# A change to a kernel

A Trainium2 kernel in Tile for eight cores. Each change is traced through the code before it is run; then its result is given, and at the end why.

## The inputs

From the reference program:

~~~python
kernel_name = 'mk_seq_postln_d1_jaxref_r8_343fdb'
_drawn_inputs = setup_float32
def setup_float32(seed: int=0):
    np.random.seed(seed)
    _w = jnp.asarray
    def _L0_attn_setup():
        import jax, jax.numpy as jnp
        import numpy as np
        NUM_HEADS = 16
        HIDDEN = 128
        HEAD_DIM = HIDDEN // NUM_HEADS
        B, L = (2, 256)
        key = jax.random.key(0)
        ks = jax.random.split(key, 5)
        scale = 1.0 / np.sqrt(HIDDEN)
        return {'x': jax.random.normal(ks[0], (B, L, HIDDEN), dtype=jnp.float32), 'Wq': jax.random.normal(ks[1], (HIDDEN, HIDDEN), dtype=jnp.float32) * scale, 'Wk': jax.random.normal(ks[2], (HIDDEN, HIDDEN), dtype=jnp.float32) * scale, 'Wv': jax.random.normal(ks[3], (HIDDEN, HIDDEN), dtype=jnp.float32) * scale, 'Wo': jax.random.normal(ks[4], (HIDDEN, HIDDEN), dtype=jnp.float32) * scale}
    _L0_attn_in = _L0_attn_setup()
    def _L0_ffn_setup():
        import jax, jax.numpy as jnp
        import numpy as np
        B, L, D = (2, 128, 128)
        HID, E, K = (256, 8, 2)
        key = jax.random.key(0)
        ks = jax.random.split(key, 4)
        std = 0.02
        return {'x': jax.random.normal(ks[0], (B, L, D), dtype=jnp.float32), 'router_scale': jnp.ones((D,), dtype=jnp.float32), 'router_w': jax.random.normal(ks[1], (D, E), dtype=jnp.float32) * std, 'gating_w': jax.random.normal(ks[2], (E, 2, HID, D), dtype=jnp.float32) * std, 'linear_w': jax.random.normal(ks[3], (E, HID, D), dtype=jnp.float32) * std, 'per_expert_scale': jnp.ones((E,), dtype=jnp.float32)}
    _L0_ffn_in = _L0_ffn_setup()
    _d = {'L0_attn_x': _L0_attn_in['x'], 'L0_attn_Wq': _L0_attn_in['Wq'], 'L0_attn_Wk': _L0_attn_in['Wk'], 'L0_attn_Wv': _L0_attn_in['Wv'], 'L0_attn_Wo': _L0_attn_in['Wo'], 'L0_ffn_router_scale': _L0_ffn_in['router_scale'], 'L0_ffn_router_w': _L0_ffn_in['router_w'], 'L0_ffn_gating_w': _L0_ffn_in['gating_w'], 'L0_ffn_linear_w': _L0_ffn_in['linear_w'], 'L0_ffn_per_expert_scale': _L0_ffn_in['per_expert_scale']}
    _x0 = _d['L0_attn_x']
    _d['L0_attn_x'] = jax.random.normal(jax.random.fold_in(jax.random.key(0), 1), (1, 2048, 128), dtype=_x0.dtype)
    del _x0
    return _d
def setup_float32(seed=0):
    import zlib
    import numpy as np
    out = dict(_drawn_inputs(seed))
    spreads = {'L0_ffn_router_scale': (1.0, 0.6), 'L0_ffn_per_expert_scale': (1.0, 0.6)}
    factors = {'L0_attn_Wq': 3.459,
     'L0_ffn_router_w': 8.0,
     'L0_ffn_gating_w': 8.0,
     'L0_ffn_linear_w': 8.0}
    for name, (base, spread) in spreads.items():
        noise = np.random.default_rng([zlib.crc32(name.encode()), seed]).standard_normal(out[name].shape)
        drawn = base * np.exp(spread * noise) if base else spread * noise
        out[name] = jnp.asarray(drawn.astype(out[name].dtype))
    for name, factor in factors.items():
        out[name] = (out[name] * factor).astype(out[name].dtype)
    return out
def setup_inputs():
    return {k: jnp.asarray(v).astype(jnp.bfloat16) for k, v in setup_float32(0).items()}
~~~

## The kernel

This version passes the check below.

~~~python
from contextlib import ExitStack
import numpy as np
import ml_dtypes
import concourse.bass as bass
import concourse.tile as tile
from concourse import mybir
from concourse.libnrt import (
    PhysicalAddress,
    get_dma_mask_from_physical,
    logical_to_physical_core_id,
)
BF = mybir.dt.bfloat16
F32 = mybir.dt.float32
F16 = mybir.dt.float16
SCALE = 0.125
ALU = mybir.AluOpType
ACT = mybir.ActivationFunctionType
N = 8
P = 128
E = 8
def input_shard_spec():
    return {"L0_attn_x": (None, ("core_a", "core_b", "hbm"), None)}
def chip_plan(arm):
    node = arm.node_id_4 & 1
    base = arm.logical - arm.logical % N
    me = arm.logical % N
    phys = [logical_to_physical_core_id(base + r, node, trn_type="TRN2") for r in range(N)]
    assert phys[me] % 8 == arm.pa.pnc
    return me, phys
def dst_of(ap, phys, sem):
    pa = PhysicalAddress.from_phys(phys)
    return bass.Dst(ap, rid=pa.rid, pnc=pa.pnc, write_sem=sem)
def bits(mask, n, taken):
    out = 0
    for e in range(16):
        if n and (mask >> e) & 1 and not (taken >> e) & 1:
            out |= 1 << e
            n -= 1
    assert n == 0
    return out
def spread_masks(me, phys):
    taken, masks = 0, {}
    far = [r for r in range(N) if get_dma_mask_from_physical(phys[me], phys[r]) != 0xFFFF]
    for r in far + [r for r in range(N) if r not in far]:
        m = bits(get_dma_mask_from_physical(phys[me], phys[r]), 2, taken)
        taken |= m
        masks[r] = m
    return masks
def const_table():
    i = np.arange(P)
    causal = (i[:, None] % 64 <= np.arange(64)[None, :]).astype(np.float32)
    block = (i[:, None] // 8 == np.arange(16)[None, :]).astype(np.float32)
    block = np.repeat(block[:, :, None], 9, axis=2).reshape(P, 144)
    hm = ((i[:, None] // 8) % 4 == np.arange(4)[None, :]).astype(np.float32)
    iota = np.tile(np.arange(8)[None, :], (P, 2)).astype(np.float32)
    pad = np.zeros((P, 28), np.float32)
    return np.concatenate([causal, block, hm, iota, pad], axis=1).astype(ml_dtypes.bfloat16)
def kernel(tc, ins, outs):
    body(tc, ins, outs)
def body(tc, ins, outs):
    nc = tc.nc
    x = ins["L0_attn_x"][0]
    out = outs[0][0]
    v, s, g, pe = nc.vector, nc.scalar, nc.gpsimd, nc.tensor
    eng = mybir.EngineType
    order = ExitStack()
    order.enter_context(tc.manual_schedule(engines={eng.PE, eng.Pool, eng.SP, eng.DVE, eng.Activation}))
    with (
        tc.tile_pool(name="sb", bufs=1) as sb,
        tc.tile_pool(name="wk", bufs=3) as wk,
        tc.tile_pool(name="pA", bufs=4, space=bass.MemoryType.PSUM) as pA,
        tc.tile_pool(name="pB", bufs=2, space=bass.MemoryType.PSUM) as pB,
        tc.tile_pool(name="pY", bufs=2, space=bass.MemoryType.PSUM) as pY,
    ):
        def bank(name, pool=pA):
            return pool.tile([P, 512], F32, tag="t", name=name)
        def bankh(name, pool=pB, dt=BF):
            return pool.tile([P, 1024], dt, tag="t", name=name)
        cst_d = nc.inline_tensor(const_table(), name="cst")
        cst = sb.tile([P, 256], BF, name="cst")
        xr = sb.tile([P, 2, P], BF, name="xr")
        wst = sb.tile([P, 4, P], BF, name="wst")
        gw = sb.tile([P, E, 2, 2, P], BF, name="gw")
        lw = sb.tile([P, E, 2, P], BF, name="lw")
        rw = sb.tile([P, E], BF, name="rw")
        rs = sb.tile([P, 1], BF, name="rs")
        pes = sb.tile([P, E], BF, name="pes")
        gsrc = ins["L0_ffn_gating_w"][:].rearrange("e t (p c) d -> p (e t) (c d)", c=2)
        lsrc = ins["L0_ffn_linear_w"][:].rearrange("e (p c) d -> p e (c d)", c=2)
        nc.sync.dma_start(out=xr[:].rearrange("p i d -> p (i d)"), in_=x.rearrange("(p i) d -> p (i d)", i=2))
        nc.scalar.dma_start(out=wst[:, 0, :], in_=ins["L0_attn_Wk"][:, :])
        nc.sync.dma_start(out=wst[:, 2, :], in_=ins["L0_attn_Wv"][:, :])
        nc.scalar.dma_start(out=wst[:, 1, :], in_=ins["L0_attn_Wq"][:, :])
        nc.sync.dma_start(out=cst[:], in_=cst_d[:, :])
        nc.sync.dma_start(out=wst[:, 3, :], in_=ins["L0_attn_Wo"][:, :])
        def load_gating(q):
            return nc.sync.dma_start(
                out=gw[:, 2 * q : 2 * q + 2].rearrange("p e t c d -> p (e t) (c d)"), in_=gsrc[:, 4 * q : 4 * q + 4]
            )
        def load_linear(q):
            return nc.sync.dma_start(
                out=lw[:, 4 * q : 4 * q + 4].rearrange("p e c d -> p e (c d)"), in_=lsrc[:, 4 * q : 4 * q + 4]
            )
        def behind(load, ins):
            tc.add_manual_dep(
                load.ins, ins.ins.name, mybir.DependencyInfo(mybir.DependencyClass.Sync, mybir.DependencyReason.DATA),
                reason="the exchange goes ahead of the later loads",
            )
        load_gating(0)
        load_gating(1)
        nc.sync.dma_start(out=rw[:], in_=ins["L0_ffn_router_w"][:, :])
        nc.sync.dma_start(out=rs[:], in_=ins["L0_ffn_router_scale"][:].unsqueeze(1))
        nc.sync.dma_start(out=pes[:], in_=ins["L0_ffn_per_expert_scale"][:].unsqueeze(0).to_broadcast([P, E]))
        load_gating(2)
        load_gating(3)
        causal, block, hmask = cst[:, 0:64], cst[:, 64:208], cst[:, 208:212]
        iota = cst[:, 212:228].rearrange("p (k e) -> p k e", k=2)
        ident = sb.tile([P, P], BF, name="ident")
        ident16 = sb.tile([P, P], F16, name="ident16")
        cenb = sb.tile([P, P], BF, name="cenb")
        cen = sb.tile([P, P], F32, name="cen")
        slots = sb.tile([P, N, 9], F32, name="slots")
        every = sb.tile([P, 2, 4, 256], BF, name="every")
        zero = sb.tile([2, 32], F16, name="zero")
        junk = sb.tile([2, N, 32], F16, name="junk")
        ones = sb.tile([1, P], BF, name="ones")
        one3 = sb.tile([3, P], BF, name="one3")
        epsc = sb.tile([3, 1], BF, name="epsc")
        parts, left = [], float(np.sqrt(np.float64(1e-5) * P))
        for _ in range(3):
            parts.append(float(np.asarray(left, ml_dtypes.bfloat16)))
            left -= parts[-1]
        onec = sb.tile([1, 256], BF, name="onec")
        vext = sb.tile([P, 2, 16, 9], F16, name="vext")
        nhalf = sb.tile([P, 1], F32, name="nhalf")
        neg1 = sb.tile([P, 1], F32, name="neg1")
        g.memset(ident[:], 1.0)
        g.affine_select(ident[:], ident[:], [[-1, P]], ALU.is_equal, 0.0, base=0, channel_multiplier=1)
        g.memset(slots[:], 0.0)
        g.memset(zero[:], 0.0)
        v.memset(onec[:], SCALE)
        v.memset(ones[:], 1.0)
        v.memset(every[:].rearrange("p i a d -> p (i a d)").bitcast(F32), 0.0)
        stack = ExitStack()
        cc = stack.enter_context(tc.collective(replica_groups=[list(range(N))], shared_outs=[slots[:], every[:], junk[:]], sems=3))
        v.memset(neg1[:], float(np.log(SCALE) - 1.0))
        v.tensor_copy(ident16[:], ident[:])
        v.tensor_scalar(cen[:], ident[:], -1.0 / P, None, op0=ALU.add)
        v.tensor_copy(cenb[:], cen[:])
        v.tensor_scalar(cen[:], cen[:], ((1.0 + 1e-6) * P) ** -0.5, None, op0=ALU.mult)
        v.memset(one3[:], 1.0)
        g.memset(vext[:, :, :, 8:9], 1.0)
        g.memset(nhalf[:], -0.5)
        g.memset(epsc[:], 0.0)
        for k in range(3):
            g.affine_select(epsc[:], epsc[:], [[0, 1]], ALU.not_equal, parts[k], base=-k, channel_multiplier=1)
        xT = sb.tile([P, 256], BF, name="xT")
        xTp = sb.tile([P, 2, P], BF, name="xTp")
        wT = sb.tile([P, 3, P], BF, name="wT")
        woT = sb.tile([P, P], F16, name="woT")
        pk = bank("pk")
        pv = bank("pv")
        pq = bank("pq")
        warm = bank("warm")
        def keep_warm(n):
            for _ in range(n):
                pe.matmul(warm[:, 0:128], lhsT=ident[:], rhs=ident[:], start=True, stop=True)
        pe.matmul(pk[:, 0:256], lhsT=ones[:], rhs=onec[:], start=True, stop=False)
        pe.matmul(pq[:, 0:256], lhsT=ones[:], rhs=onec[:], start=True, stop=False)
        keep_warm(11)
        pt = bankh("pt")
        pwk, pwv, pwq = bankh("pwk", pY), bankh("pwv", pY), bankh("pwq")
        for i in range(2):
            pe.transpose(pt[:, i * 128 : i * 128 + 128], xr[:, i, :], ident[:])
        v.tensor_copy(xT[:].rearrange("d (p i) -> d i p", i=2), pt[:, 0:256].rearrange("d (i p) -> d i p", i=2))
        keep_warm(1)
        pe.transpose(pwk[:, 0:128], wst[:, 0, :], ident[:])
        s.mul(wT[:, 0, :], pwk[:, 0:128], SCALE)
        pe.transpose(pwv[:, 0:128], wst[:, 2, :], ident[:])
        v.tensor_copy(wT[:, 2, :], pwv[:, 0:128])
        keep_warm(3)
        for i in range(2):
            pe.matmul(pk[:, i * 128 : i * 128 + 128], lhsT=xT[:, i * 128 : i * 128 + 128], rhs=wT[:, 0, :], start=False, stop=(i == 1))
        ek = wk.tile([P, 256], F32, name="ek")
        s.activation(ek[:], pk[:, 0:256], ACT.Exp, bias=neg1[:], scale=1.0 / SCALE)
        for i in range(2):
            pe.matmul(pv[:, i * 128 : i * 128 + 128], lhsT=xT[:, i * 128 : i * 128 + 128], rhs=wT[:, 2, :], start=True, stop=True)
        v.tensor_copy(vext[:, :, :, 0:8], pv[:, 0:256].rearrange("p (i h e) -> p i h e", i=2, e=8))
        pe.transpose(pwq[:, 0:128], wst[:, 1, :], ident[:])
        s.mul(wT[:, 1, :], pwq[:, 0:128], SCALE)
        phk = sb.tile([P, 2, P], F16, name="phk")
        v.scalar_tensor_tensor(phk[:].rearrange("p i d -> p (i d)"), ek[:], SCALE, pk[:, 0:256], op0=ALU.min, op1=ALU.max)
        keep_warm(5)
        pe.matmul(pq[:, 0:256], lhsT=wT[:, 1, :], rhs=xT[:], start=False, stop=True)
        pe.matmul(warm[:, 256:384], lhsT=wst[:, 3, :], rhs=cenb[:], start=True, stop=True)
        pst = bank("pst", pB)
        ve = vext[:].rearrange("p i h e -> p i (h e)")
        for i in range(2):
            pe.matmul(pst[:, 0:144], lhsT=phk[:, i, :], rhs=ve[:, i], start=(i == 0), stop=(i == 1))
        own = wk.tile([P, 16, 9], F32, name="own")
        mine = sb.tile([P, 9], F32, name="mine")
        v.tensor_tensor(own[:].rearrange("p h e -> p (h e)"), pst[:, 0:144], block, op=ALU.mult)
        eq = wk.tile([P, 256], F32, name="eq")
        s.activation(eq[:], pq[:, 0:256], ACT.Exp, bias=neg1[:], scale=1.0 / SCALE)
        qT = sb.tile([P, 256], F16, name="qT")
        v.scalar_tensor_tensor(qT[:], eq[:], SCALE, pq[:, 0:256], op0=ALU.min, op1=ALU.max)
        made_mine = v.tensor_reduce(mine[:], own[:].rearrange("p h e -> p e h"), mybir.AxisListType.X, ALU.add)
        behind(load_linear(0), made_mine)
        load_linear(1)
        rwf = sb.tile([P, E], F32, name="rwf")
        g.tensor_tensor(rwf[:], rw[:], rs[:].to_broadcast([P, E]), op=ALU.mult)
        for arm in tc.SwitchCoreId([mybir.EngineType.Pool], n=256):
            me, phys = chip_plan(arm)
            masks = spread_masks(me, phys)
            tr = []
            for r in range(N):
                m = masks[r]
                if r > me:
                    tr.append(bass.RemoteDMATransfer(dma_engine_mask=m, srcs=[mine[:]], dsts=[dst_of(slots[:, me, :], phys[r], cc.sems[0].sem)]))
                else:
                    tr.append(bass.RemoteDMATransfer(dma_engine_mask=m, srcs=[zero[:]], dsts=[dst_of(junk[:, me, :], phys[r], cc.sems[0].sem)]))
            cc.remote_dma_fused(tr)
        pkT = bankh("pkT", dt=F16)
        for i in range(2):
            pe.transpose(pkT[:, i * 128 : i * 128 + 128], phk[:, i, :], ident16[:])
        kT = sb.tile([P, 256], F16, name="kT")
        s.copy(kT[:], pkT[:, 0:256])
        s.copy(woT[:], warm[:, 256:384])
        qx = sb.tile([P, 4, 256], F16, name="qx")
        def spread_q(e, i):
            for j in range(4):
                e.tensor_scalar(qx[:, j, i * 128 : i * 128 + 128], qT[:, i * 128 : i * 128 + 128], hmask[:, j : j + 1], None, op0=ALU.mult)
        spread_q(v, 0)
        g.tensor_tensor(
            qx[:, :, 128:256], qT[:, 128:256].unsqueeze(1).to_broadcast([P, 4, P]),
            hmask.unsqueeze(2).to_broadcast([P, 4, P]), op=ALU.mult,
        )
        pre = sb.tile([P, 3, 144], F16, name="pre")
        pss = bank("pss", pB)
        def sum_states():
            for c, (i, n) in enumerate(((0, 64), (0, 128), (1, 64))):
                pe.matmul(pss[:, c * 144 : c * 144 + 144], lhsT=phk[0:n, i, :], rhs=ve[0:n, i], start=True, stop=True)
        def pre_states(lo, n):
            v.tensor_tensor(
                pre[:, lo : lo + n], pss[:, lo * 144 : (lo + n) * 144].rearrange("p (c f) -> p c f", c=n),
                block.unsqueeze(1).to_broadcast([P, n, 144]), op=ALU.mult,
            )
        class T:
            pass
        tl = [T(), T()]
        gT = sb.tile([P, E, 2, 2, P], BF, name="gT")
        pg = [None] * 4
        def turn_gating(k):
            pg[k] = bankh("pg", pY)
            for c in range(8):
                e = 2 * k + c // 4
                pe.transpose(pg[k][:, c * 128 : c * 128 + 128], gw[:, e, c % 4 // 2, c % 2, :], ident[:])
        def copy_gating(k):
            s.copy(gT[:, 2 * k : 2 * k + 2].rearrange("p e t c h -> p (e t c h)"), pg[k][:])
        def load_gelu():
            tiny = sb.tile([1, 1], F32, name="tiny")
            s.activation(tiny[:], gT[0:1, 5, 1, 1, 127:128], ACT.Gelu_apprx_tanh)
        rh = sb.tile([P, 2, E], BF, name="rh")
        wa = sb.tile([P, 2, E], BF, name="wa")
        pesh = sb.tile([P, E], F32, name="pesh")
        def router_weights():
            tl[0].pr = pr = bank("pr", pB)
            pe.matmul(pr[:, 0:8], lhsT=cen[:], rhs=rwf[:], start=True, stop=True)
        def split(dst, lo, k):
            pr = tl[0].pr[:, lo : lo + 8]
            if k == 0:
                v.tensor_copy(dst[:, 0, :], pr)
            else:
                v.tensor_tensor(dst[:, 1, :], pr, dst[:, 0, :], op=ALU.subtract)
        def router_weights2():
            pr = tl[0].pr
            for k in range(2):
                pe.matmul(pr[:, 16:24], lhsT=wst[:, 3, :], rhs=rh[:, k, :], start=(k == 0), stop=(k == 1))
        sm = sb.tile([P, 2, 16, 64], F16, name="sm")
        x1T = sb.tile([P, 2, P], F16, name="x1T")
        x1c = sb.tile([P, 2, E, P], F16, name="x1c")
        comb = sb.tile([P, 2, E], F16, name="comb")
        ps = {}
        wy = []
        def warm_y(n):
            if not wy:
                wy.append(bank("warm_y", pY))
            for _ in range(n):
                pe.matmul(wy[0][:, 0:128], lhsT=ident[:], rhs=ident[:], start=True, stop=True)
        def scores(i, q):
            p_ = ps[i, q] = bank("psc")
            for ch in range(2):
                t0 = i * 128 + ch * 64
                pe.matmul(
                    p_[64 * ch : 64 * ch + 64, 0:256],
                    lhsT=kT[32 * q : 32 * q + 32, t0 : t0 + 64], rhs=qx[32 * q : 32 * q + 32, :, t0 : t0 + 64],
                    start=True, stop=True, tile_position=(32 * q, 64 * ch),
                )
        def mask(i, q):
            p_ = ps[i, q]
            v.tensor_tensor(
                sm[:, i, 4 * q : 4 * q + 4, :], p_[:, 0:256].rearrange("p (j t) -> p j t", j=4),
                causal.unsqueeze(1).to_broadcast([P, 4, 64]), op=ALU.mult,
            )
        def inter(i):
            t = tl[i]
            t.po = bank("po")
            qt = qT[:, i * 128 : i * 128 + 128]
            pe.matmul(t.po[:, 0:144], lhsT=qt, rhs=ext[:], start=True, stop=False)
            if i == 1:
                pe.matmul(t.po[:, 0:144], lhsT=qt, rhs=pre[:, 1, :], start=False, stop=False)
            pe.matmul(
                t.po[64:128, 0:144], lhsT=qT[:, i * 128 + 64 : i * 128 + 128], rhs=pre[:, 2 * i, :],
                start=False, stop=False, tile_position=(0, 64),
            )
        def local(i, lo=0, hi=16):
            t = tl[i]
            for h in range(lo, hi):
                for ch in range(2):
                    a = 64 * ch
                    pe.matmul(
                        t.po[a : a + 64, h * 9 : h * 9 + 9], lhsT=sm[a : a + 64, i, h, :], rhs=vext[a : a + 64, i, h, :],
                        start=False, stop=(h == 15), tile_position=(a, a),
                    )
        def recip(i):
            t = tl[i]
            t.rec = wk.tile([P, 16], F32, name="rec")
            v.reciprocal(t.rec[:].unsqueeze(2), t.po[:, 0:144].rearrange("p (h e) -> p h e", e=9)[:, :, 8:9])
        def divide(i):
            t = tl[i]
            po3 = t.po[:, 0:144].rearrange("p (h e) -> p h e", e=9)
            t.o = wk.tile([P, P], F16, name="o_")
            v.scalar_tensor_tensor(
                t.o[:].rearrange("p (h e) -> p h e", e=8), t.rec[:].unsqueeze(2).to_broadcast([P, 16, 8]), 1e6 / (SCALE * SCALE),
                po3[:, :, 0:8], op0=ALU.min, op1=ALU.mult,
            )
        def turn(i):
            t = tl[i]
            t.poT = bankh("poT", dt=F16)
            pe.transpose(t.poT[:, 0:128], t.o[:], ident16[:])
        def turned(i):
            t = tl[i]
            t.oT = wk.tile([P, P], F16, name="oT")
            v.tensor_copy(t.oT[:].rearrange("d (two p) -> d p two", two=2), t.poT[:, 0:128].rearrange("d (p two) -> d p two", two=2))
        def resid_x(i):
            t = tl[i]
            t.ph = bank("ph")
            pe.matmul(t.ph[:, 0:128], lhsT=xTp[:, i, :], rhs=cenb[:], start=True, stop=False)
            pe.matmul(t.ph[:, 128:129], lhsT=one3[:], rhs=epsc[:], start=False, stop=False)
            for k in range(2):
                pe.matmul(t.ph[:, 136:144], lhsT=xTp[:, i, :], rhs=rh[:, k, :], start=False, stop=False)
        def resid_o(i):
            t = tl[i]
            pe.matmul(t.ph[:, 0:128], lhsT=t.oT[:], rhs=woT[:], start=False, stop=False)
            for k in range(2):
                pe.matmul(t.ph[:, 136:144], lhsT=t.oT[:], rhs=wa[:, k, :], start=False, stop=(k == 1))
        def norm1(i):
            t = tl[i]
            sq = wk.tile([P, P + 1], F32, name="sq")
            t.var = wk.tile([P, 1], F32, name="var")
            s.activation(sq[:], t.ph[:, 0:129], ACT.Square, scale=float(P) ** -0.5, accum_out=t.var[:])
            t.h = wk.tile([P, P], F16, name="h16")
            s.copy(t.h[:], t.ph[:, 0:128])
            t.r = wk.tile([P, 2], F32, name="rr")
            g.tensor_tensor(t.r[:, 0:1], t.var[:], nhalf[:], op=ALU.pow)
            e2 = 1e-11 / (1.0 + 1e-6)
            g.tensor_scalar(t.r[:, 1:2], t.var[:], e2 - 1e-5, e2, op0=ALU.add, op1=ALU.max)
            g.tensor_tensor(t.r[:, 1:2], t.r[:, 1:2], nhalf[:], op=ALU.pow)
        def logits(i):
            t = tl[i]
            t.lg = wk.tile([P, E], F32, name="lg")
            v.tensor_copy(t.lg[:], t.ph[:, 136:144])
            t.top = wk.tile([P, 8], F32, name="top")
            v.max(t.top[:], t.lg[:])
        def norm1b(i):
            t = tl[i]
            t.diag = wk.tile([P, P], F16, name="diag")
            v.tensor_scalar(t.diag[:], ident16[:], t.r[:, 0:1], None, op0=ALU.mult)
        def norm1c(i):
            t = tl[i]
            px = bank("px", pB)
            pe.matmul(px[:, 0:128], lhsT=t.h[:], rhs=t.diag[:], start=True, stop=True)
            s.copy(x1T[:, i, :], px[:, 0:128])
        def route(i):
            t = tl[i]
            ix = wk.tile([P, 8], mybir.dt.uint32, name="ix")
            v.max_index(ix[:], t.top[:], t.lg[:])
            t.ix = ix
            t.mid = wk.tile([P, 1], F32, name="mid")
            v.tensor_scalar(t.mid[:], t.top[:, 0:1], t.top[:, 1:2], -0.5, op0=ALU.add, op1=ALU.mult)
        def chosen(i):
            t = tl[i]
            eq2 = wk.tile([P, 2, E], F32, name="eq2")
            v.tensor_tensor(eq2[:], iota, t.ix[:, 0:2].unsqueeze(2).to_broadcast([P, 2, E]), op=ALU.is_equal)
            t.m = wk.tile([P, E], F32, name="m")
            v.tensor_tensor(t.m[:], eq2[:, 0, :], eq2[:, 1, :], op=ALU.add)
            v.tensor_tensor(t.m[:], t.m[:], pesh[:], op=ALU.mult)
        def route2(i):
            t = tl[i]
            bias = wk.tile([P, 1], F32, name="bias")
            v.tensor_tensor(bias[:], t.mid[:], t.r[:, 1:2], op=ALU.mult)
            t.th = wk.tile([P, E], F32, name="th")
            s.activation(t.th[:], t.lg[:], ACT.Tanh, bias=bias[:], scale=t.r[:, 1:2])
        def weights(i):
            t = tl[i]
            v.scalar_tensor_tensor(comb[:, i, :], t.th[:], 1.0, t.m[:], op0=ALU.add, op1=ALU.mult)
        pcs = {}
        def combine(i, b):
            pc = pcs[i, b] = bank("pc", pB)
            for k in range(4):
                pe.matmul(pc[:, k * 128 : k * 128 + 128], lhsT=comb[:, i, 4 * b + k : 4 * b + k + 1].to_broadcast([P, P]), rhs=ident16[:], start=True, stop=True)
        def combined(i, b):
            pc = pcs[i, b]
            x1b = x1T[:, i, :].unsqueeze(1).to_broadcast([P, 4, P])
            pc3 = pc[:].rearrange("p (k t) -> p k t", k=4)
            if i == 0:
                v.tensor_tensor(x1c[:, i, 4 * b : 4 * b + 4, :], pc3, x1b, op=ALU.mult)
            else:
                cb = wk.tile([P, 4, P], F16, name="cb")
                s.copy(cb[:], pc3)
                g.tensor_tensor(x1c[:, i, 4 * b : 4 * b + 4, :], cb[:], x1b, op=ALU.mult)
        ga = sb.tile([P, 2, 4, 512], BF, name="ga")
        def gate0(i, u):
            p0 = bank("p0")
            for k in range(4):
                pe.matmul(p0[:, k * 128 : k * 128 + 128], lhsT=gT[:, 2 * u + k // 2, 0, k % 2, :], rhs=x1T[:, i, :], start=True, stop=True)
            s.activation(ga[:, i, u, :], p0[:], ACT.Gelu_apprx_tanh)
        p1s, ats = {}, {}
        def gate1(i, u):
            p1 = bank("p1")
            for k in range(4):
                pe.matmul(p1[:, k * 128 : k * 128 + 128], lhsT=gT[:, 2 * u + k // 2, 1, k % 2, :], rhs=x1c[:, i, 2 * u + k // 2, :], start=True, stop=True)
            p1s[i, u] = p1
        def act(i, u):
            at = ats[i, u] = wk.tile([P, 512], BF, name="at")
            v.tensor_tensor(at[:], ga[:, i, u, :], p1s[i, u][:], op=ALU.mult)
        def lin(i, u):
            at = ats[i, u]
            if u == 0:
                tl[i].py = bank("py", pY)
                pe.matmul(tl[i].py[:, 0:128], lhsT=x1T[:, i, :], rhs=ident16[:], start=True, stop=False)
            for k in range(4):
                pe.matmul(tl[i].py[:, 0:128], lhsT=at[:, k * 128 : k * 128 + 128], rhs=lw[:, 2 * u + k // 2, k % 2, :], start=False, stop=(u == 3 and k == 3))
        y = sb.tile([P, 2, P], BF, name="y")
        def norm2(i):
            o = tl[i].py[:, 0:128]
            st = wk.tile([P, 6], F32, name="st")
            v.bn_stats(st[:], o)
            mv = wk.tile([P, 2], F32, name="mv")
            v.bn_aggr(mv[:], st[:])
            rr = wk.tile([P, 1], F32, name="rr2")
            v.tensor_scalar(rr[:], mv[:, 1:2], 1e-5, None, op0=ALU.add)
            g.tensor_tensor(rr[:], rr[:], nhalf[:], op=ALU.pow)
            v.tensor_scalar(y[:, i, :], o, mv[:, 0:1], rr[:], op0=ALU.subtract, op1=ALU.mult)
        def gather(i):
            sem = cc.sems[1 + i]
            for arm in tc.SwitchCoreId([mybir.EngineType.Pool], n=256):
                me, phys = chip_plan(arm)
                m = get_dma_mask_from_physical(phys[me], phys[0])
                tr = []
                for two, half in ((0, 0x0FF0), (1, 0xF00F)):
                    dst = every[64 * (me % 2) : 64 * (me % 2) + 64, i, me // 2, two * 128 : two * 128 + 128]
                    tr.append(bass.RemoteDMATransfer(dma_engine_mask=m & half, srcs=[y[64 * two : 64 * two + 64, i, :]], dsts=[dst_of(dst, phys[0], sem.sem)]))
                cc.remote_dma_fused(tr)
                if me == 0:
                    total = sum(get_dma_mask_from_physical(phys[r], phys[0]).bit_count() for r in range(N))
                    cc.wait_inc(sem, total, acquire=[every[:, i]])
        def store(i):
            dst = out.rearrange("(a b i p two) d -> b i p a (two d)", a=4, b=2, i=2, two=2)
            for b in range(2):
                (nc.sync if b == 0 else nc.scalar).dma_start(out=dst[b, i], in_=every[64 * b : 64 * b + 64, i])
        g.tensor_copy(xTp[:].rearrange("d i (two p) -> d i p two", two=2), xT[:].rearrange("d (i p two) -> d i p two", i=2, two=2))
        g.tensor_scalar(pesh[:], pes[:], 0.5, None, op0=ALU.mult)
        ext = sb.tile([P, 144], F16, name="ext")
        tot = sb.tile([P, 9], F32, name="tot")
        def collect():
            cc.wait_inc(cc.sems[0], 16, acquire=[slots[:], junk[:]])
            v.tensor_reduce(tot[:], slots[:].rearrange("p r e -> p e r"), mybir.AxisListType.X, ALU.add)
            pre_states(0, 1)
            v.tensor_tensor(
                ext[:].rearrange("p (h e) -> p h e", e=9), block.rearrange("p (h e) -> p h e", e=9),
                tot[:].unsqueeze(1).to_broadcast([P, 16, 9]), op=ALU.mult,
            )
        turn_gating(0)
        copy_gating(0)
        sum_states()
        router_weights()
        turn_gating(1)
        copy_gating(1)
        split(rh, 0, 0)
        split(rh, 0, 1)
        for q in range(4):
            scores(0, q)
        turn_gating(2)
        copy_gating(2)
        mask(0, 0)
        mask(0, 1)
        router_weights2()
        mask(0, 2)
        turn_gating(3)
        copy_gating(3)
        load_gelu()
        collect()
        mask(0, 3)
        inter(0)
        local(0, 0, 12)
        scores(1, 0)
        scores(1, 1)
        local(0, 12, 16)
        split(wa, 16, 0)
        split(wa, 16, 1)
        mask(1, 0)
        scores(1, 2)
        warm_y(8)
        recip(0)
        pre_states(1, 2)
        divide(0)
        mask(1, 1)
        turn(0)
        turned(0)
        resid_x(0)
        resid_o(0)
        norm1(0)
        mask(1, 2)
        scores(1, 3)
        inter(1)
        mask(1, 3)
        local(1)
        warm_y(8)
        logits(0)
        norm1b(0)
        recip(1)
        norm1c(0)
        divide(1)
        gate0(0, 0)
        turn(1)
        turned(1)
        resid_x(1)
        resid_o(1)
        norm1(1)
        route(0)
        chosen(0)
        route2(0)
        gate0(0, 1)
        weights(0)
        combine(0, 0)
        combined(0, 0)
        logits(1)
        norm1b(1)
        combine(0, 1)
        norm1c(1)
        combined(0, 1)
        gate1(0, 0)
        gate0(0, 2)
        act(0, 0)
        route(1)
        gate1(0, 1)
        gate0(0, 3)
        chosen(1)
        route2(1)
        act(0, 1)
        weights(1)
        lin(0, 0)
        gate1(0, 2)
        gate0(1, 0)
        combine(1, 0)
        combined(1, 0)
        act(0, 2)
        lin(0, 1)
        gate1(0, 3)
        combine(1, 1)
        combined(1, 1)
        act(0, 3)
        gate0(1, 1)
        lin(0, 2)
        gate0(1, 2)
        gate1(1, 0)
        lin(0, 3)
        act(1, 0)
        gate0(1, 3)
        norm2(0)
        gate1(1, 1)
        lin(1, 0)
        act(1, 1)
        gather(0)
        gate1(1, 2)
        lin(1, 1)
        act(1, 2)
        gate1(1, 3)
        lin(1, 2)
        act(1, 3)
        lin(1, 3)
        norm2(1)
        gather(1)
        order.close()
        stack.close()
        for i in range(2):
            store(i)
~~~

## The check

Each version is built for the chip and then run in the instruction-level simulator with its race detector on. The run must end, and the outputs must be finite and agree with the reference within bounds. A version can fail by a data race, a semaphore race, a deadlock, NaN or inf, wrong values, a read of memory that it has not written, or a refusal by the build. The simulator fills memory that was never written with NaN and refuses most reads of bytes that still belong to an earlier tile. Tile gives a tile its slot at its first write; tiles of one tag take their slots in the order in which the code first writes them, while other ready work may be reordered; a deadlock over slots is found when the kernel is built.

## Change 1, to the kernel above

~~~diff
--- before.py
+++ after.py
@@ -124,6 +124,7 @@
         zero = sb.tile([2, 32], F16, name="zero")
         junk = sb.tile([2, N, 32], F16, name="junk")
         ones = sb.tile([1, P], BF, name="ones")
+        zrow = sb.tile([1, 144], BF, name="zrow")
         one3 = sb.tile([3, P], BF, name="one3")
         epsc = sb.tile([3, 1], BF, name="epsc")
         parts, left = [], float(np.sqrt(np.float64(1e-5) * P))
@@ -140,6 +141,7 @@
         g.memset(zero[:], 0.0)
         v.memset(onec[:], SCALE)
         v.memset(ones[:], 1.0)
+        v.memset(zrow[:], 0.0)
         v.memset(every[:].rearrange("p i a d -> p (i a d)").bitcast(F32), 0.0)
         stack = ExitStack()
         cc = stack.enter_context(tc.collective(replica_groups=[list(range(N))], shared_outs=[slots[:], every[:], junk[:]], sems=3))
@@ -237,11 +239,12 @@
         )
         pre = sb.tile([P, 3, 144], F16, name="pre")
         pss = bank("pss", pB)
+        raw = sb.tile([P, 288], F16, name="raw")
         def sum_states():
             for c, (i, n) in enumerate(((0, 64), (0, 128), (1, 64))):
                 pe.matmul(pss[:, c * 144 : c * 144 + 144], lhsT=phk[0:n, i, :], rhs=ve[0:n, i], start=True, stop=True)
-        def pre_states(lo, n):
-            v.tensor_tensor(
+        def pre_states(e, lo, n):
+            e.tensor_tensor(
                 pre[:, lo : lo + n], pss[:, lo * 144 : (lo + n) * 144].rearrange("p (c f) -> p c f", c=n),
                 block.unsqueeze(1).to_broadcast([P, n, 144]), op=ALU.mult,
             )
@@ -296,23 +299,25 @@
                     lhsT=kT[32 * q : 32 * q + 32, t0 : t0 + 64], rhs=qx[32 * q : 32 * q + 32, :, t0 : t0 + 64],
                     start=True, stop=True, tile_position=(32 * q, 64 * ch),
                 )
-        def mask(i, q):
+        def mask(i, q, e=v):
             p_ = ps[i, q]
-            v.tensor_tensor(
+            e.tensor_tensor(
                 sm[:, i, 4 * q : 4 * q + 4, :], p_[:, 0:256].rearrange("p (j t) -> p j t", j=4),
                 causal.unsqueeze(1).to_broadcast([P, 4, 64]), op=ALU.mult,
             )
-        def inter(i):
+        def before(i):
             t = tl[i]
             t.po = bank("po")
-            qt = qT[:, i * 128 : i * 128 + 128]
-            pe.matmul(t.po[:, 0:144], lhsT=qt, rhs=ext[:], start=True, stop=False)
             if i == 1:
-                pe.matmul(t.po[:, 0:144], lhsT=qt, rhs=pre[:, 1, :], start=False, stop=False)
+                pe.matmul(t.po[:, 0:144], lhsT=qT[:, 128:256], rhs=pre[:, 1, :], start=True, stop=False)
+            else:
+                pe.matmul(t.po[:, 0:144], lhsT=ones[:], rhs=zrow[:], start=True, stop=False)
             pe.matmul(
                 t.po[64:128, 0:144], lhsT=qT[:, i * 128 + 64 : i * 128 + 128], rhs=pre[:, 2 * i, :],
                 start=False, stop=False, tile_position=(0, 64),
             )
+        def ahead(i):
+            pe.matmul(tl[i].po[:, 0:144], lhsT=qT[:, i * 128 : i * 128 + 128], rhs=ext[:], start=False, stop=True)
         def local(i, lo=0, hi=16):
             t = tl[i]
             for h in range(lo, hi):
@@ -320,7 +325,7 @@
                     a = 64 * ch
                     pe.matmul(
                         t.po[a : a + 64, h * 9 : h * 9 + 9], lhsT=sm[a : a + 64, i, h, :], rhs=vext[a : a + 64, i, h, :],
-                        start=False, stop=(h == 15), tile_position=(a, a),
+                        start=False, stop=False, tile_position=(a, a),
                     )
         def recip(i):
             t = tl[i]
@@ -470,50 +475,58 @@
             for b in range(2):
                 (nc.sync if b == 0 else nc.scalar).dma_start(out=dst[b, i], in_=every[64 * b : 64 * b + 64, i])
         g.tensor_copy(xTp[:].rearrange("d i (two p) -> d i p two", two=2), xT[:].rearrange("d (i p two) -> d i p two", i=2, two=2))
-        g.tensor_scalar(pesh[:], pes[:], 0.5, None, op0=ALU.mult)
         ext = sb.tile([P, 144], F16, name="ext")
         tot = sb.tile([P, 9], F32, name="tot")
         def collect():
             cc.wait_inc(cc.sems[0], 16, acquire=[slots[:], junk[:]])
             v.tensor_reduce(tot[:], slots[:].rearrange("p r e -> p e r"), mybir.AxisListType.X, ALU.add)
-            pre_states(0, 1)
+        def collect2():
             v.tensor_tensor(
                 ext[:].rearrange("p (h e) -> p h e", e=9), block.rearrange("p (h e) -> p h e", e=9),
                 tot[:].unsqueeze(1).to_broadcast([P, 16, 9]), op=ALU.mult,
             )
+        g.tensor_scalar(pesh[:], pes[:], 0.5, None, op0=ALU.mult)
         turn_gating(0)
         copy_gating(0)
         sum_states()
         router_weights()
+        scores(0, 0)
         turn_gating(1)
         copy_gating(1)
+        s.copy(raw[:], pss[:, 144:432])
+        g.tensor_tensor(
+            pre[:, 1:3], raw[:].rearrange("p (c f) -> p c f", c=2), block.unsqueeze(1).to_broadcast([P, 2, 144]), op=ALU.mult
+        )
         split(rh, 0, 0)
         split(rh, 0, 1)
-        for q in range(4):
-            scores(0, q)
+        scores(0, 1)
+        scores(0, 2)
+        scores(0, 3)
         turn_gating(2)
         copy_gating(2)
         mask(0, 0)
+        pre_states(v, 0, 1)
         mask(0, 1)
         router_weights2()
         mask(0, 2)
         turn_gating(3)
         copy_gating(3)
         load_gelu()
+        before(0)
+        scores(1, 0)
+        local(0, 0, 12)
         collect()
         mask(0, 3)
-        inter(0)
-        local(0, 0, 12)
-        scores(1, 0)
+        collect2()
+        local(0, 12, 16)
+        ahead(0)
         scores(1, 1)
-        local(0, 12, 16)
         split(wa, 16, 0)
+        mask(1, 0)
         split(wa, 16, 1)
-        mask(1, 0)
         scores(1, 2)
-        warm_y(8)
         recip(0)
-        pre_states(1, 2)
+        warm_y(4)
         divide(0)
         mask(1, 1)
         turn(0)
@@ -521,14 +534,15 @@
         resid_x(0)
         resid_o(0)
         norm1(0)
-        mask(1, 2)
+        mask(1, 2, v)
         scores(1, 3)
-        inter(1)
+        before(1)
         mask(1, 3)
         local(1)
-        warm_y(8)
+        ahead(1)
         logits(0)
         norm1b(0)
+        warm_y(8)
         recip(1)
         norm1c(0)
         divide(1)
~~~

### Trace

1. The hunks in order.
- `zrow`, [1,144] BF, is added in `sb` (288 bytes per partition) and set by `v.memset(zrow[:], 0.0)` before the collective opens.
- `raw`, [128,288] F16, is added in `sb` (576 bytes). `pre_states` takes an engine argument.
- `mask` takes an engine, default `v`.
- `inter` becomes `before` (no `ext` term; a zero matmul opens `po` for tile 0) and `ahead` (the `ext` term, last, `stop=True`).
- `local` always has `stop=False`.
- `pesh` moves a few lines down. `collect` splits into `collect` and `collect2`.
- Main sequence: `scores(0, 0)` goes earlier; ACT copies `pss[:, 144:432]` to `raw`; Pool forms `pre[:, 1:3]`; DVE forms `pre[:, 0]` after `mask(0, 0)`; `before(0)`, `scores(1, 0)` and `local(0, 0, 12)` precede `collect`; the `warm_y` calls move.

2. Names. Every call of `inter` is gone: `before(0)`, `before(1)`, `ahead(0)` and `ahead(1)` replace both. `pre_states(1, 2)` is gone, and the only remaining call is `pre_states(v, 0, 1)`. `mask(1, 2, v)` gives the default. `ext` and `tot` are created before the call of `collect`, and the closures `ahead` and `collect2` run after that. Nothing is left undefined.

3. Are the new operands legal? GpSimd cannot touch PSUM. The new `g.tensor_tensor` reads `raw` and `block`, both SBUF, and writes `pre`, also SBUF; the PSUM read is made by ACT in `s.copy(raw[:], pss[:, 144:432])`. Shapes: `raw` seen as [128,2,144], `block` broadcast to [128,2,144], `pre[:, 1:3]` [128,2,144]. An F16 operand times a BF one on Pool has the form of the existing `qx` product, but legality rests on elementwise conversion to fp32, not on that precedent alone; the Trainium skill says the ordinary elementwise path on GpSimd computes in fp32. The engines passed as `e` are all `v`, so DVE makes every PSUM read there, one PSUM input each.

4. Is every part of `pre` written before its read? `pss` column groups: c=0 is the first 64 rows of tile 0, c=1 all of tile 0, c=2 the first 64 rows of tile 1. `raw` takes columns 144..431, which are c=1 and c=2, and these land in `pre[:, 1]` and `pre[:, 2]`. `before(0)` reads `pre[:, 0]`, written by `pre_states(v, 0, 1)` earlier in program order. `before(1)` reads `pre[:, 1]` and `pre[:, 2]`, written by Pool earlier. All three indices match. `block` holds zeros and ones, so rounding to F16 before the product rather than after gives the same kept value. The magnitudes are sums of at most 128 products of small features and `vext`, far inside F16 range.

5. Does `pss` suffer a bank conflict? PE finishes three matmuls there, ACT reads columns 144..431 and DVE reads columns 0..143. ACT and DVE reading one bank at once would raise a collision by the Trainium skill's PSUM page, even on disjoint columns. No line orders the two by hand, but Tile serialises any same-bank pair of two engines within a tensor, so the ACT copy precedes the DVE read. That costs time only. DVE waits for ACT, and ACT's earlier work is `copy_gating(0)` and `copy_gating(1)`, which wait on PE transposes issued before. No cycle.

6. Accumulation in `po` for tile 0. `pe.matmul(t.po[:, 0:144], lhsT=ones[:], rhs=zrow[:], start=True, stop=False)`: K=1, lhsT [1,128], rhs [1,144], output [128,144], both BF. `ones` and `zrow` are memset on DVE well before. It clears the bank's bits over four quadrants, writes zeros and sets bits on columns 0..143. The matmul on partitions 64..127 then adds. `local` h=0 adds to columns 0..8, h=7 to 63..71, h=15 to 135..143, for a=0 and a=64. `ahead(0)` adds on all 128 partitions. No second `start=True` falls in this bank while the group is open, because `po` owns its slot.
Could dropping `stop=(h == 15)` leave a group open? `ahead(i)` follows the last `local` of each tile and carries `stop=True` over all columns, before `recip(i)`. By the skill, `last_mm` has no effect on the data anyway.

7. Tile 1: `before(1)` opens with `pre[:, 1]` on 128 partitions and `start=True`, then `pre[:, 2]` on the upper 64, `local(1)`, `ahead(1)`. The sum is what `inter(1)` plus `local(1)` gave: ext, pre1, pre2 and local, once each. For tile 0: zero, pre0, local, ext, also complete. Only the fp32 addition order changes.

8. Row tiles. The skill warns that two TensorE writes from different row tiles to one bank and quadrant can collide. `local` uses (0,0) for partitions 0..63 and (64,64) for 64..127, so those two touch different quadrants. New is a full-array matmul (`ahead`) after (64,64) tiles in the same quadrants. Does it run beside them? The full matmul needs row groups 0..3, so it shares the row group with each earlier tile and is not a concurrent disjoint row tile. Matmuls complete in program order. The opposite transition, K=1 in row group 0 followed by K=128, likewise overlaps in row group 0. The K=128 tile at (0,64) before (64,64) overlaps in rows 64..127. The suspicion closes on the tiling modes, which differ wherever two different row tiles here write one quadrant of `po`.

9. Slots of pA (four). First writes: `pk, pq, warm, pv`, then psc00, psc01, psc02, psc03, po0, psc10, psc11, psc12, ph0, psc13, po1. psc00 can take the slot of `pv`, whose last reader is the copy to `vext`; psc03 needs `warm`, released by `s.copy(woT[:], ...)`. po0 needs a release by `mask(0, 0)`; psc10 by `mask(0, 1)`; both masks stand before `collect` on DVE. psc11 takes the slot freed by `mask(0, 2)`; psc12 the one from `mask(0, 3)`, after the tot reduction and with no need of PE. ph0 can take the slot of psc10 after `mask(1, 0)`; psc13 and po1 can take those of po0 after `divide(0)` and psc11 after `mask(1, 1)`, or psc12 after `mask(1, 2)`. Each release is ahead of a PE wait that does not feed it.

10. Slots of pB (two): pss and pr are live together; poT0 takes the slot of pss, now released even earlier. pr is released by `split(wa, 16, 1)`, before `px` needs a slot. pY: `warm_y` is first written after `pg[3]`, last in `warm_y(8)` after `ahead(1)`, before `py` at `lin(0, 0)`. Fine.

11. Does queue order deadlock? DVE: masks 0..2, tot, `mask(0, 3)`, ext, `split(wa)`. PE: `before(0)`, `scores(1, 0)`, `local(0, 0, 12)` (reads `sm` heads 0..11, masks 0..2), `local(0, 12, 16)` (mask 3), `ahead(0)` (ext), `scores(1, 1)`. `mask(1, 0)` reads psc10, issued before `ahead`. ACT issues the copy to `raw` without any dependency on the exchange. Pool sends its remote transfers, does `qx`, `xTp`, `pesh` and `pre[:, 1:3]`; the last waits on ACT, which no later Pool work feeds. No arrow turns back. Across cores, every send precedes every wait on `cc.sems[0]`, and the count is still 8 senders at 2 engines, 16.

12. `pesh` is still written before `chosen(0)`. `scores(0, 0)` reads `kT` and `qx[..., 0:128]`, both already written. `recip(0)` follows `ahead(0)` and reads column 8 of each head, now including the exchanged term.

13. Forecast: nothing fails. The riskiest new access is the late `ext` matmul into `po` after the tiled `local` matmuls; it is closed by the zero matmul's `start=True` over all 144 columns and by `ahead` preceding `recip`. The three users of `pss` come next, closed by Tile's same-bank ordering. A pass is expected.

Verdict before the run: it passes the check (chance of passing: 90 in 100).

### Result

The version passed the check.

## Why change 1 passed

A near version read memory that it had not written, or went out of bounds:

~~~text
concourse.bass_interp.WorkerFailure: Worker process crashed during simulation: 2 (exit code 1), 4 (exit code 1)
Worker 2 raised RuntimeError: Attempt to read data for psum tensor po_599 (id: 21) accessed memory that's potentially conflicting with
- psc_545 (line 76, id: 14)
(The other workers' errors are in this exception's `raised`, and on stderr.)
~~~

From that version to this one:

~~~diff
--- before.py
+++ after.py
@@ -125,4 +125,5 @@
         junk = sb.tile([2, N, 32], F16, name="junk")
         ones = sb.tile([1, P], BF, name="ones")
+        zrow = sb.tile([1, 144], BF, name="zrow")
         one3 = sb.tile([3, P], BF, name="one3")
         epsc = sb.tile([3, 1], BF, name="epsc")
@@ -141,4 +142,5 @@
         v.memset(onec[:], SCALE)
         v.memset(ones[:], 1.0)
+        v.memset(zrow[:], 0.0)
         v.memset(every[:].rearrange("p i a d -> p (i a d)").bitcast(F32), 0.0)
         stack = ExitStack()
@@ -309,7 +311,9 @@
             if i == 1:
                 pe.matmul(t.po[:, 0:144], lhsT=qT[:, 128:256], rhs=pre[:, 1, :], start=True, stop=False)
+            else:
+                pe.matmul(t.po[:, 0:144], lhsT=ones[:], rhs=zrow[:], start=True, stop=False)
             pe.matmul(
                 t.po[64:128, 0:144], lhsT=qT[:, i * 128 + 64 : i * 128 + 128], rhs=pre[:, 2 * i, :],
-                start=(i == 0), stop=False, tile_position=(0, 64),
+                start=False, stop=False, tile_position=(0, 64),
             )
         def ahead(i):
@@ -534,7 +538,7 @@
         scores(1, 3)
         before(1)
-        ahead(1)
         mask(1, 3)
         local(1)
+        ahead(1)
         logits(0)
         norm1b(0)
~~~

The easiest place to break is how `po` opens for tile 0. `local(0)` adds with `start=False` into partitions 0..63 and 64..127, and `ahead(0)` adds last, so earlier matmuls must between them start all 128 partitions.

In the near version the only opening write was the `pre[:, 2 * i, :]` matmul into `t.po[64:128, 0:144]` with `start=(i == 0)`. The skill's PSUM page limits a `first_mm` clear to the bank and the quadrants written, so partitions 0..63 stayed unopened. The tile's slot had held a score tile, and `scores` had set its bits there. The first `start=False` matmul on the lower half, likely `local(0)` at a=0, therefore had to read old bytes. The message says just that: a read of `po_599` met `psc_545`. That `po_599` is tile 0 is likely, since tile 1 opens with `pre[:, 1, :]` over all 128 partitions.

Here `pe.matmul(t.po[:, 0:144], lhsT=ones[:], rhs=zrow[:], start=True, stop=False)` writes zeros to 128 partitions and 144 columns, and all later matmuls add. In the original kernel `inter(0)` opened the bank with the full `ext` matmul.

The trace in hindsight. The forecast was right. Step 6 decided it: the zero matmul "clears the bank's bits over four quadrants, writes zeros" on columns 0..143, and no second start falls in the open group. Step 7 counts each term once per tile, and step 13 names the same line.

Step 9 is false in saying `mask(0, 3)` has "no need of PE": it reads the score tile that `scores(0, 3)` writes on PE. That matmul is issued before `before(0)`, so the slot conclusion stands.

The pass settles the slot order at the build and, for the simulator, the sharing of `pss` between ACT and DVE, and the mixed `raw` product on Pool. How the chip treats the row-tile transitions of step 8 is not run.

To carry over. When the full-width matmul that opened a PSUM accumulation group is moved to the end, check that other `start=True` matmuls in that bank cover between them every partition quadrant that later `start=False` matmuls add to. Its columns need not match those of a later matmul that lies wholly outside them, since the clear spans the whole bank: `resid_x` starts on columns 0..127 and adds in columns 128 and 136..143.
